# A change to a kernel

A Trainium2 kernel in Tile for eight cores. Each change is traced through the code before it is run; then its result is given, and at the end why.

## The inputs

From the reference program:

~~~python
kernel_name = 'mk_adj_resnorm_d4_adj_512_c9a5fb'
~~~

The reference program's inputs, by name, type and shape, before any split over the cores:

~~~text
x: bfloat16 [2708, 512]
adj: bfloat16 [2708, 2708]
L0_gnn_Wks: bfloat16 [8, 512, 64]
L0_gnn_Wqs: bfloat16 [8, 512, 64]
L0_gnn_Wvs: bfloat16 [8, 512, 64]
L0_gnn_Wo: bfloat16 [8, 64, 512]
L1_gnn_W: bfloat16 [512, 512]
L1_gnn_b: bfloat16 [512]
L2_gnn_weight: bfloat16 [512, 512]
L2_gnn_bias: bfloat16 [512]
L2_gnn_node_w: bfloat16 [512, 1]
L2_gnn_edge_w: bfloat16 [512, 512]
L3_gnn_W: bfloat16 [512, 512]
L3_gnn_b: bfloat16 [512]
~~~

## The kernel

This version passes the check below. Parts that the changes do not touch are left out, as marked.

~~~python
import concourse.bass as bass
from concourse import mybir
from concourse.libnrt import PhysicalAddress, get_dma_mask_from_physical, logical_to_physical_core_id
from contextlib import ExitStack
BF = mybir.dt.bfloat16
F32 = mybir.dt.float32
AF = mybir.ActivationFunctionType
ALU = mybir.AluOpType
AX = mybir.AxisListType
N = 2708
D = 512
NC = 8
RQ = 340
RS = 352
NT = 22
QT = [(0, 0, 128), (1, 128, 128), (2, 256, 84)]
WQKV = ["L0_gnn_Wks", "L0_gnn_Wqs", "L0_gnn_Wvs"]
RG = [list(range(NC))]
EPS = 1e-5
M0, M1, M2 = list(range(0, 8)), list(range(8, 16)), list(range(16, 22))
GROUPS = {
    128: [[0, 1, 2, 3], [4, 5, 6, 7], [8, 9, 10, 11], [12, 13, 14, 15], [16, 17, 18, 19], [20, 21]],
    84: [list(range(0, 6)), list(range(6, 12)), list(range(12, 18)), list(range(18, 22))],
}
def input_shard_spec():
    return {}
class K:
    pass
def after(g, dma, name):
    g.tc.add_manual_dep(dma.ins, name, mybir.DependencyInfo(mybir.DependencyClass.Sync, mybir.DependencyReason.DATA))
def load_first(g):
    nc, ins, cst = g.nc, g.ins, g.cst
# ... lines 33 to 36 left out
    g.x = cst.tile([128, 3, D], BF, name="x_own")
    g.wqkv = g.big.tile([128, 3, 8, 4, 64], BF, name="wqkv", tag="pT")
# ... lines 39 to 42 left out
    g.adj = g.big.tile([128, 3, NC, RS], BF, name="adj_own", tag="rows", bufs=2)
# ... lines 44 to 48 left out
def load_w(g, i, key, h0, h1, eng=None):
    return (eng or g.nc.sync).dma_start(out=g.wqkv[:, i, h0:h1].rearrange("p h k c -> p h (k c)"), in_=g.ins[key][h0:h1].rearrange("h (p k) c -> p h (k c)", k=4))
def load_adj(g, t):
    nc, adj = g.nc, g.ins["adj"]
    qt, q0, sz = QT[t]
    return (nc.sync.dma_start(out=g.adj[0:sz, qt, 0:7, 0:RQ], in_=adj[bass.ds(g.start + q0, sz), 0:7 * RQ].rearrange("q (r c) -> q r c", c=RQ)),
            nc.sync.dma_start(out=g.adj[0:sz, qt, 7, 12:RQ], in_=adj[bass.ds(g.start + q0, sz), 7 * RQ:N]))
def load_second(g, name):
    ds = [load_w(g, 2, WQKV[2], 2, 8), *load_adj(g, 1), *load_adj(g, 2),
          load_w(g, 0, "L0_gnn_Wks", 4, 8), load_w(g, 1, "L0_gnn_Wqs", 4, 8)]
    for d in ds:
        after(g, d, name)
def load_third(g, name):
    nc, ins, cst = g.nc, g.ins, g.cst
    def w512(key, tag, bufs=1, src=None):
        t = cst.tile([128, 4, D], BF, name="w_" + key, tag=tag, bufs=bufs)
        src = ins[key] if src is None else src
        after(g, nc.sync.dma_start(out=t[:], in_=src.rearrange("(k p) o -> p k o", p=128)), name)
        return t
    g.wo = w512("wo", "wo", src=ins["L0_gnn_Wo"].rearrange("h k o -> (h k) o"))
    g.w1 = w512("L1_gnn_W", "wraw", 2)
    g.w3 = w512("L3_gnn_W", "wraw", 2)
    g.e = w512("L2_gnn_edge_w", "w_e")
    g.load_w2 = lambda: w512("L2_gnn_weight", "wraw", 2)
    def row(key, src):
        t = cst.tile([128, D], BF, name=key)
        after(g, nc.sync.dma_start(out=t[:], in_=src.to_broadcast([128, D])), name)
        return t
    g.b1 = row("b1", ins["L1_gnn_b"][:].unsqueeze(0))
    g.b3 = row("b3", ins["L3_gnn_b"][:].unsqueeze(0))
    g.b2 = row("b2", ins["L2_gnn_bias"][:].unsqueeze(0))
    g.nw = row("nw", ins["L2_gnn_node_w"].rearrange("d o -> o d"))
def load_diagonal(g):
    g.diag = g.work.tile([128, 6, 128], BF, name="diag", tag="adj_rem", bufs=2)
    for qt, q0, sz in QT:
        g.nc.sync.dma_start(out=g.diag[0:sz, qt, 0:sz], in_=g.ins["adj"][bass.ds(g.start + q0, sz), bass.ds(g.start + q0, sz)])
def constants(g):
    nc, cst = g.nc, g.cst
    nc.scalar.preload_act_table_set("natural_log_exp_and_others")
    g.idf = cst.tile([128, 128], F32, name="idf")
    nc.gpsimd.memset(g.idf[:], 0.0)
    nc.gpsimd.affine_select(out=g.idf[:], in_=g.idf[:], compare_op=ALU.not_equal, fill=1.0, base=0, pattern=[[-1, 128]], channel_multiplier=1)
    g.idb = cst.tile([128, 128], BF, name="idb")
    nc.vector.tensor_copy(out=g.idb[:], in_=g.idf[:])
    g.eps = cst.tile([128, 1], F32, name="eps")
    nc.gpsimd.memset(g.eps[:], EPS)
    g.ones_f = cst.tile([128, 128], F32, name="ones_f")
    nc.gpsimd.memset(g.ones_f[:], 1.0)
    g.ones_b = cst.tile([128, 128], BF, name="ones_b")
    nc.gpsimd.memset(g.ones_b[:], 1.0)
    g.rden = cst.tile([128, 3, 8], F32, name="rden")
    nc.gpsimd.memset(g.rden[:], 1.0)
    g.dinv = cst.tile([128, 3], F32, name="dinv")
    nc.gpsimd.memset(g.dinv[:], 1.0)
def psum_b(g, dt=F32):
    n = 512 if dt == F32 else 1024
    if g.ps2 is None:
        return g.psb.tile([128, n], dt, name="pB", tag="B")
    return g.ps2.tile([128, n], dt, name="pW", tag="W", bufs=2)
def psum_c(g, dt=F32):
    return g.ps2.tile([128, 512 if dt == F32 else 1024], dt, name="pC", tag="C", bufs=6)
def psum_a(g, dt=F32):
    return g.psa.tile([128, 2, 512 if dt == F32 else 1024], dt, name="pA", tag="A")
def psum_1(g, dt=F32):
    g.turn1 = (g.turn1 + 1) % 5
    if g.turn1 < 3:
        return psum_a(g, dt)[:, 0]
    return g.psb.tile([128, 512 if dt == F32 else 1024], dt, name="pB", tag="BO"[g.turn1 - 3])
def pack_shared(eng, rem, t):
    eng(out=rem.rearrange("p a (r b) -> p a r b", b=16), in_=t[:, :, 256:RS].rearrange("p r (a b) -> p a r b", b=16))
def adj_pack(g, t):
    qt, q0, sz = QT[t]
    rem = g.work.tile([128, 6, 128], BF, name="adj_rem", tag="adj_rem", bufs=2)
    pack_shared(g.nc.vector.tensor_copy, rem[0:sz], g.adj[0:sz, qt])
    return rem
def adj_transpose(g, t, rem, mts, ps, copies):
    nc = g.nc
    qt, q0, sz = QT[t]
    for i, mt in enumerate(mts):
        src = g.adj[0:sz, qt, mt % 8, (mt // 8) * 128:(mt // 8) * 128 + 128] if mt < 16 else rem[0:sz, mt - 16, :]
        nc.tensor.transpose(ps[:, i, 0:sz], src, g.idb[0:sz, 0:sz])
    n = len(mts) // len(copies)
    for c, eng in enumerate(copies):
        eng(out=g.adjT[:, mts[0] + c * n:mts[0] + c * n + n, q0:q0 + sz], in_=ps[:, c * n:c * n + n, 0:sz])
def sum_tile(g, part, mT, t, m0=0, m1=NT):
    qt, q0, sz = QT[t]
    with g.nc.allow_low_precision("sums of bf16 terms are made in fp32 and rounded once"):
        g.nc.vector.tensor_reduce(out=part[:, q0:q0 + sz], in_=mT[:, m0:m1, q0:q0 + sz].rearrange("p m q -> p q m"), axis=AX.X, op=ALU.add)
def sum_rows(g, out, part, more=None):
    nc = g.nc
    ps = psum_c(g)
    for t, (qt, q0, sz) in enumerate(QT):
        nc.tensor.matmul(ps[0:sz, qt:qt + 1], lhsT=part[:, q0:q0 + sz], rhs=g.ones_b[:, 0:1], start=True, stop=(more is None or t == 2), skip_group_check=True)
        if more is not None and t < 2:
            nc.tensor.matmul(ps[0:sz, qt:qt + 1], lhsT=more[:, q0:q0 + sz], rhs=g.ones_b[:, 0:1], start=False, stop=True, skip_group_check=True)
    for sz, a, b in ((128, 0, 2), (84, 2, 3)):
        nc.vector.tensor_copy(out=out[0:sz, a:b], in_=ps[0:sz, a:b])
def root_degrees(g):
    nc, cst = g.nc, g.cst
    g.degeps = cst.tile([128, 3], F32, name="degeps")
    g.droot = cst.tile([128, 3], F32, name="droot")
    nc.gpsimd.tensor_scalar(out=g.degeps[:], in0=g.dinv[:], scalar1=EPS, scalar2=None, op0=ALU.mult)
    nc.scalar.activation(out=g.droot[:], in_=g.dinv[:], func=AF.Ln)
    nc.scalar.activation(out=g.dinv[:], in_=g.droot[:], func=AF.Exp, scale=-0.5)
    nc.scalar.activation(out=g.droot[:], in_=g.droot[:], func=AF.Exp, scale=0.5)
def root_diagonals(g):
    nc = g.nc
    d = g.work.tile([128, 6, 128], BF, name="droot_diag", tag="adj_rem", bufs=2)
    g.ddiag = d
    f = g.ys.tile([128, D], F32, name="droot_full", tag="y")[:, 0:128]
    nc.gpsimd.tensor_scalar(out=f, in0=g.idf[:], scalar1=g.droot[:, 2:3], scalar2=None, op0=ALU.mult)
    nc.gpsimd.tensor_copy(out=d[:, 0], in_=f)
    nc.gpsimd.tensor_tensor(out=d[:, 1], in0=f, in1=d[:, 0], op=ALU.subtract)
def add_identity(g, op):
    nc = g.nc
    for t in range(2):
        own = g.adjT[:, bass.ds(g.pid_v + 8 * t, 1), 128 * t:128 * t + 128]
        nc.vector.tensor_tensor(out=own, in0=own, in1=g.idb[:].unsqueeze(1), op=op)
def transpose_weight(g, w, wt, k, ps=None, eng=None):
    nc = g.nc
    ps = psum_b(g, BF) if ps is None else ps
    for ot in range(4):
        nc.tensor.transpose(ps[:, ot * 128:ot * 128 + 128], w[:, ot, k * 128:k * 128 + 128], g.idb[:])
    (eng or nc.vector.tensor_copy)(out=wt[:, k, :], in_=ps[:, 0:512])
def edge_norm(g):
    nc, cst = g.nc, g.cst
    sq = g.work.tile([128, 6, 128], BF, name="edge_sq", tag="k_rem", bufs=2)
    rows = cst.tile([128, 4], F32, name="edge_rows")
    g.negc = cst.tile([128, 1], F32, name="negc")
    for k in range(4):
        nc.scalar.activation(out=sq[:, 0:4, :].rearrange("p a b -> p (a b)"), in_=g.e[:, k, :], func=AF.Square, accum_out=rows[:, k:k + 1])
    ps = psum_c(g)
    nc.tensor.matmul(ps[:, 0:4], lhsT=g.ones_f[:], rhs=rows[:], start=True, stop=True)
    nc.vector.tensor_reduce(out=g.negc[:], in_=ps[:, 0:4], axis=AX.X, op=ALU.add)
    nc.vector.tensor_scalar(out=g.negc[:], in0=g.negc[:], scalar1=-1.0, scalar2=None, op0=ALU.mult)
def fast_ok(g):
    nc = g.nc
    w = g.work.tile([128, 2 * RS], F32, name="ok_work", tag="k_own")
# ... lines 187 to 193 left out
    for qt, q0, sz in QT:
        nc.vector.scalar_tensor_tensor(out=junk[0:sz, 0:sz], in0=g.diag[0:sz, qt, 0:sz], scalar=1.0, in1=g.idb[0:sz, 0:sz], op0=ALU.mult, op1=ALU.mult, accum_out=v[0:sz, 27 + qt:28 + qt])
    nc.vector.tensor_tensor(out=lo, in0=v, in1=lo, op=ALU.is_ge)
    nc.vector.tensor_tensor(out=hi, in0=v, in1=hi, op=ALU.is_le)
    nc.vector.tensor_tensor(out=lo, in0=lo, in1=hi, op=ALU.mult)
    nc.vector.tensor_reduce(out=ok, in_=lo, axis=AX.X, op=ALU.min)
    return ok
def count_bad(g):
    nc = g.nc
    ps = psum_b(g)
    nc.tensor.matmul(ps[0:1, 0:NC], lhsT=g.ones_f[:, 0:1], rhs=g.okall[:, :, 0], start=True, stop=True)
    n = g.small.tile([1, 1], F32, name="n_ok", tag="n_ok", bufs=1)
    nc.vector.tensor_reduce(out=n[:], in_=ps[0:1, 0:NC], axis=AX.X, op=ALU.add)
    g.flag = g.cst.tile([1, 1], mybir.dt.int32, name="flag")
    nc.vector.tensor_scalar(out=g.flag[:], in0=n[:], scalar1=128.0 * NC - 0.5, scalar2=None, op0=ALU.is_lt)
def ln_moments(g, y, sz):
    nc, small = g.nc, g.small
    st = small.tile([128, 6], F32, name="bn", tag="bn")
    mv = small.tile([128, 2], F32, name="mv", tag="mv")
    nc.vector.bn_stats(out=st[0:sz], in_=y[0:sz, :])
    nc.vector.bn_aggr(out=mv[0:sz], in_=st[0:sz])
    return mv
def ln_scale(g, mv, sz, eps=None):
    nc = g.nc
    eps = g.eps[0:sz] if eps is None else eps
    rs = g.small.tile([128, 1], F32, name="rs", tag="rs")
    nc.scalar.activation(out=rs[0:sz], in_=mv[0:sz, 1:2], func=AF.Ln, bias=eps)
    nc.scalar.activation(out=rs[0:sz], in_=rs[0:sz], func=AF.Exp, scale=-0.5)
    return rs
def ln_stats(g, y, sz):
    mv = ln_moments(g, y, sz)
    return mv, ln_scale(g, mv, sz)
def normal(eng, out, y, mv, rs, sz):
    eng.tensor_scalar(out=out, in0=y[0:sz, :], scalar1=mv[0:sz, 0:1], scalar2=rs[0:sz], op0=ALU.subtract, op1=ALU.mult)
def normal_act(g, out, y, mv, rs, sz):
    nc = g.nc
    nm = g.small.tile([128, 1], F32, name="nm", tag="nm")
    nc.vector.scalar_tensor_tensor(out=nm[0:sz], in0=mv[0:sz, 0:1], scalar=-1.0, in1=rs[0:sz], op0=ALU.mult, op1=ALU.mult)
    nc.scalar.activation(out=out, in_=y[0:sz, :], func=AF.Identity, scale=rs[0:sz], bias=nm[0:sz])
def send_row_tile(cc, sems, dst, src, t):
    if t == 2:
        cc.remote_dma_broadcast_einops(dst[:, 16:22, :], src[0:96, 2, :], remote_sem=sems[3], repeat="R (a b) f -> S (R b) a f", sizes={"a": 6, "b": 16})
        cc.wait_inc(sems[3], 16, acquire=[dst[:, 16:22, :]])
    elif t == 1:
        cc.remote_dma_broadcast_einops(dst[:, 8:16, :], src[:, 1, :], remote_sem=sems[2], repeat="R p f -> S p R f")
        cc.wait_inc(sems[2], 16, acquire=[dst[:, 8:16, :]])
    else:
        for h in range(2):
            cc.remote_dma_broadcast_einops(dst[:, 0:8, 256 * h:256 * h + 256], src[:, 0, 256 * h:256 * h + 256], remote_sem=sems[h], repeat="R p f -> S p R f")
            cc.wait_inc(sems[h], 16, acquire=[dst[:, 0:8, 256 * h:256 * h + 256]])
def row_tile(g, name, tag):
    t = g.rows.tile([128, 3, D], BF, name=name, tag=tag)
    g.nc.gpsimd.memset(t[64:96, 2, :], 0.0)
    return t
def attention(g):
    nc, tc, cst, work = g.nc, g.tc, g.cst, g.work
    wk, wq, wv = g.wqkv[:, 0], g.wqkv[:, 1], g.wqkv[:, 2]
    xT = work.tile([128, 4, RQ], BF, name="xT", tag="xT")
# ... lines 252 to 257 left out
    kown = work.tile([128, 4, RS], BF, name="k_own", tag="k_own")
    nc.gpsimd.memset(kown[:, :, RQ:RS], 0.0)
    q = work.tile([128, 4, RQ], BF, name="q_own", tag="q_own")
    vown = work.tile([128, 4, 2, 130], BF, name="v_own", tag="vown")
    vsh = work.tile([128, 4, 130], BF, name="v_shared", tag="vsh")
# ... lines 263 to 265 left out
    kall = [g.kh.tile([128, NC, RS], BF, name="k_all%d" % j, tag="kh%d" % j) for j in range(4)]
    vbuf = g.big.tile([128, NT * 520], BF, name="v_all", tag="rows", bufs=2)
# ... lines 268 to 271 left out
    def proj_qk(j, w, ps):
        for k in range(4):
            for h in range(2):
                nc.tensor.matmul(ps[64 * h:64 * h + 64, 0:RQ], lhsT=w[:, 2 * j + h, k, :], rhs=xT[:, k, :], start=(k == 0), stop=(k == 3))
    def proj_v(t, j0, j1, ps, eng):
        qt, q0, sz = QT[t]
        n = (j1 - j0) * 128
        for k in range(4):
            nc.tensor.matmul(ps[0:sz, 0:n], lhsT=xT[:, k, q0:q0 + sz], rhs=wv[:, 2 * j0:2 * j1, k, :], start=(k == 0), stop=(k == 3))
        dst = vsh[0:sz, j0:j1] if qt == 2 else vown[:, j0:j1, qt, :]
        return eng(out=dst.rearrange("p j (h c) -> p j h c", c=65)[:, :, :, 0:64], in_=ps[0:sz, 0:n].rearrange("p (j h c) -> p j h c", h=2, c=64))
    col = ExitStack()
    cc = col.enter_context(tc.collective(replica_groups=RG, shared_outs=[k[:] for k in kall] + [vbuf[:]], sems=11))
    def send_k(j):
        cc.remote_dma_broadcast_einops(kall[j][:], kown[:, j, :], remote_sem=cc.sems[j], repeat="R p f -> S p R f")
        cc.wait_inc(cc.sems[j], 16, acquire=[kall[j][:]])
    def send_v(j):
        cc.remote_dma_broadcast_einops(vall[:, j], vown[:, j], remote_sem=cc.sems[4 + j], repeat="R p t f -> S p R t f")
        cc.wait_inc(cc.sems[4 + j], 16, acquire=[vall[:, j]])
    def send_vsh(dst, src, sem):
        cc.remote_dma_broadcast_einops(dst, src, remote_sem=sem, repeat="R (a b) f -> S (R b) a f", sizes={"a": 6, "b": 16})
        cc.wait_inc(sem, 16, acquire=[dst])
    def pack_k(j):
        krem[j] = work.tile([128, 6, 128], BF, name="k_rem", tag="k_rem", bufs=2)
        pack_shared(nc.gpsimd.tensor_copy, krem[j][:], kall[j])
    ps = psum_1(g)
    proj_qk(0, wk, ps)
    nc.scalar.copy(out=kown[:, 0, 0:RQ], in_=ps[:, 0:RQ])
    send_k(0)
    ps = psum_1(g)
    proj_qk(0, wq, ps)
    nc.vector.tensor_copy(out=q[:, 0, :], in_=ps[:, 0:RQ])
    for t in range(3):
        ev = proj_v(t, 0, 1, psum_1(g), nc.vector.tensor_copy if t == 1 else nc.scalar.copy)
    send_v(0)
    send_vsh(vallsh0, vsh[0:96, 0, :], cc.sems[8])
    load_second(g, ev.ins.name)
    g.adjT = cst.tile([128, NT, RQ], BF, name="adjT")
    rem = adj_pack(g, 0)
    for mts, engs in ((M0, [nc.scalar.copy, nc.vector.tensor_copy]), (M1, [nc.scalar.copy, nc.vector.tensor_copy]), (M2, [nc.vector.tensor_copy])):
        adj_transpose(g, 0, rem, mts, psum_1(g, BF).rearrange("p (i c) -> p i c", c=128), engs)
    oT = work.tile([128, 4, RQ], BF, name="oT", tag="oT")
    order = [(j, t) for j in (0, 1) for t in range(3)] + [(j, t) for t in range(3) for j in (2, 3)]
    steps = [(j, t, gi) for j, t in order for gi in range(len(GROUPS[QT[t][2]]))]
    pt = {}
    ocur = {}
    def scores(j, t, gi):
        qt, q0, sz = QT[t]
        mts = GROUPS[sz][gi]
        s = psum_a(g)
        for i, mt in enumerate(mts):
            kc = kall[j][:, mt % 8, (mt // 8) * 128:(mt // 8) * 128 + 128] if mt < 16 else krem[j][:, mt - 16, :]
            for h in range(2):
                nc.tensor.matmul(s[:, h, i * sz:i * sz + sz], lhsT=kc[64 * h:64 * h + 64], rhs=q[64 * h:64 * h + 64, j, q0:q0 + sz], start=True, stop=True)
        n = len(mts)
        p = g.pp.tile([128, 2, 512], BF, name="p", tag="p")
        nc.scalar.activation(out=p[:, :, 0:n * sz], in_=s[:, :, 0:n * sz], func=AF.Exp, scale=0.125)
        pt[j, t, gi] = p
    def mask(j, t, gi, eng=None):
        qt, q0, sz = QT[t]
        mts = GROUPS[sz][gi]
        n = len(mts)
        eng = nc.vector if eng is None else eng
        pv = pt[j, t, gi][:, :, 0:n * sz].rearrange("p h (i q) -> p h i q", q=sz)
        eng.tensor_tensor(out=pv, in0=pv, in1=g.adjT[:, mts[0]:mts[0] + n, q0:q0 + sz].unsqueeze(1).to_broadcast([128, 2, n, sz]), op=ALU.mult)
    def values(j, mt, h):
        if mt < 16:
            return vall[:, j, mt % 8, mt // 8, 65 * h:65 * h + 65]
        if j == 0:
            return vallsh0[:, mt - 16, 65 * h:65 * h + 65]
        return vallsh[:, mt - 16, (2 * j - 2 + h) * 65:(2 * j - 2 + h) * 65 + 65]
    def av(d, j, t, gi):
        qt, q0, sz = QT[t]
        gs = GROUPS[sz]
        if gi == 0:
            ocur[0] = psum_a(g)[:, 0] if (j, t) == (3, 2) else g.psb.tile([128, 512], F32, name="o", tag="O")
        o = ocur[0]
        p = pt.pop((j, t, gi))
        for i, mt in enumerate(gs[gi]):
            for h in range(2):
                nc.tensor.matmul(o[0:sz, 65 * h:65 * h + 65], lhsT=p[:, h, i * sz:i * sz + sz], rhs=values(j, mt, h), start=(mt == 0 and h == 0), stop=(mt == NT - 1 and h == 1), skip_group_check=True)
        if gi == len(gs) - 1:
            normalise(d, j, t, o)
    pre, post, ons = [], [], []
    def normalise(d, j, t, o):
        qt, q0, sz = QT[t]
        ov = work.tile([128, 2, 65], F32, name="o_sb", tag="o_sb", bufs=2)
        rc = g.rden[:, qt, 2 * j:2 * j + 2]
        on = work.tile([128, 2, 64], BF, name="on", tag="on", bufs=4)
        nc.vector.tensor_copy(out=ov[0:sz].rearrange("p h c -> p (h c)"), in_=o[0:sz, 0:130])
        nc.vector.reciprocal(out=rc[0:sz], in_=ov[0:sz, :, 64])
        nc.vector.tensor_tensor(out=on[0:sz], in0=ov[0:sz, :, 0:64], in1=rc[0:sz].unsqueeze(2).to_broadcast([sz, 2, 64]), op=ALU.mult)
        ons.append((t, on))
        if j < 2 and t < 2 or j == 2:
            return
        done = list(ons)
        ons.clear()
        def finish():
            ps = psum_b(g, BF)
            for i, (u, tile) in enumerate(done):
                _, u0, us = QT[u]
                c0 = u0 if j < 2 else 128 * i
                nc.tensor.transpose(ps[:, c0:c0 + us], tile[0:us].rearrange("p h c -> p (h c)"), g.idb[0:us, 0:us])
            if j < 2:
                nc.vector.tensor_copy(out=oT[:, j, :], in_=ps[:, 0:RQ])
            else:
                nc.vector.tensor_copy(out=oT[:, 2:4, q0:q0 + sz], in_=ps[:, 0:256].rearrange("p (j c) -> p j c", c=128)[:, :, 0:sz])
        if j < 3:
            pre.append((d + 2, finish))
        else:
            post.append((d + 1, finish))
        if j == 3:
            st = {}
            def project():
                ps = psum_b(g)
                for i in range(4):
                    nc.tensor.matmul(ps[0:sz, :], lhsT=oT[:, i, q0:q0 + sz], rhs=g.wo[:, i, :], start=(i == 0), stop=(i == 3))
                y = g.ys.tile([128, D], F32, name="y", tag="y")
                nc.vector.tensor_tensor(out=y[0:sz, :], in0=ps[0:sz, :], in1=g.x[0:sz, qt, :], op=ALU.add)
                st["y"] = y
                st["mv"] = ln_moments(g, y, sz)
            def scale():
                st["rs"] = ln_scale(g, st["mv"], sz)
            def send():
                normal(nc.vector, g.x1b[0:sz, qt, :], st["y"], st["mv"], st["rs"], sz)
                send_row_tile(g.cc1, g.cc1.sems, g.x1all, g.x1b, t)
                if t < 2:
                    normal(nc.gpsimd, g.x1f[0:sz, qt, :], st["y"], st["mv"], st["rs"], sz)
                else:
                    normal_act(g, g.x1f[0:sz, qt, :], st["y"], st["mv"], st["rs"], sz)
            pre.append((d + 2, project))
            post.extend([(d + 2, scale), (d + 3, send)])
    def run_k(j):
        ps = psum_b(g)
        proj_qk(j, wk, ps)
        nc.vector.tensor_copy(out=kown[:, j, 0:RQ], in_=ps[:, 0:RQ])
    def run_q(j):
        ps = psum_b(g)
        proj_qk(j, wq, ps)
        nc.vector.tensor_copy(out=q[:, j, :], in_=ps[:, 0:RQ])
    def degree(t):
        qt, q0, sz = QT[t]
        if t == 0:
            g.degs = work.tile([128, 3, RS], BF, name="degrees", tag="k_own")
        a = g.adj[0:sz, qt]
        for n in (4, 2):
            nc.gpsimd.tensor_tensor(out=a[:, 0:n], in0=a[:, 0:n], in1=a[:, n:2 * n], op=ALU.add)
        nc.gpsimd.tensor_tensor(out=g.degs[0:sz, qt], in0=a[:, 0], in1=a[:, 1], op=ALU.add)
    rems = {}
    def run_adj(t, mts):
        if mts[0] == 0:
            rems[t] = adj_pack(g, t)
        ps = psum_b(g, BF)[:].rearrange("p (i c) -> p i c", c=128)
        adj_transpose(g, t, rems[t], mts, ps, [nc.vector.tensor_copy])
    def run_v(t, j0, j1):
        return proj_v(t, j0, j1, psum_b(g), nc.vector.tensor_copy)
    def run_v1():
        ps = psum_b(g)
        for t, (qt, q0, sz) in enumerate(QT):
            for k in range(4):
                nc.tensor.matmul(ps[0:sz, 128 * t:128 * t + 128], lhsT=xT[:, k, q0:q0 + sz], rhs=wv[:, 2:4, k, :], start=(k == 0), stop=(k == 3), skip_group_check=True)
        ev = nc.vector.tensor_copy(out=vown[:, 1].rearrange("p t (h c) -> p t h c", c=65)[:, :, :, 0:64], in_=ps[:, 0:256].rearrange("p (t h c) -> p t h c", h=2, c=64))
        nc.vector.tensor_copy(out=vsh[0:84, 1].rearrange("p (h c) -> p h c", c=65)[:, :, 0:64], in_=ps[0:84, 256:384].rearrange("p (h c) -> p h c", c=64))
        send_v(1)
        send_vsh_pairs(1, 2, cc.sems[9])
        return ev
    def send_vsh_pairs(j0, j1, sem):
        send_vsh(vallsh[:, :, 130 * j0 - 130:130 * j1 - 130], vsh[0:96, j0:j1, :].rearrange("p j c -> p (j c)"), sem)
    def open_x1():
        col.close()
        g.x1f = g.rows.tile([128, 3, D], F32, name="x1f", tag="xf")
        g.x1b = row_tile(g, "x1b", "xb")
        g.x1all = g.big.tile([128, NT, D], BF, name="x1_all", tag="rows", bufs=2)
        g.col1 = ExitStack()
        g.cc1 = g.col1.enter_context(tc.collective(replica_groups=RG, shared_outs=[g.x1all[:]], sems=4))
    g.w1T = cst.tile([128, 4, D], BF, name="w1T")
    g.w3T = cst.tile([128, 4, D], BF, name="w3T")
    jobs = {
        0: [lambda: run_k(1), lambda: send_k(1)], 1: [lambda: run_q(1)], 2: [lambda: load_third(g, run_v1().ins.name)],
        3: [lambda: run_adj(1, M0)], 4: [lambda: run_adj(1, M1)], 5: [lambda: run_adj(1, M2)],
        6: [lambda: run_adj(2, M0)], 7: [lambda: run_adj(2, M1)], 8: [lambda: run_adj(2, M2), lambda: pack_k(1)],
        9: [lambda: run_k(2), lambda: send_k(2)], 10: [lambda: run_q(2), lambda: load_diagonal(g)],
        11: [lambda: run_k(3), lambda: send_k(3)], 12: [lambda: run_q(3)],
        13: [lambda: run_v(0, 2, 4), lambda: degree(0)], 14: [lambda: run_v(1, 2, 4), lambda: send_v(2), lambda: send_v(3)],
        15: [lambda: run_v(2, 2, 4), lambda: send_vsh_pairs(2, 4, cc.sems[10]), lambda: pack_k(2), lambda: degree(1)],
        16: [lambda: pack_k(3), lambda: degree(2), open_x1],
        17: [lambda: nc.gpsimd.tensor_scalar(out=g.b1[:], in0=g.b1[:], scalar1=1.0 / 128, scalar2=None, op0=ALU.mult)],
    }
    more = [lambda k=k: transpose_weight(g, g.w1, g.w1T, k) for k in range(4)]
    for d, job in zip((17, 18, 19, 21), more):
        jobs.setdefault(d, []).append(job)
    pack_k(0)
    nav, masked = 0, set()
    for n in range(0, len(steps) + 6, 2):
        d = n // 2
        if n < len(steps):
            scores(*steps[n])
            scores(*steps[n + 1])
        while pre and pre[0][0] <= d:
            pre.pop(0)[1]()
        lag = 6
        while nav < min(n + 2 - lag, len(steps)):
            av(d, *steps[nav])
            nav += 1
        for job in jobs.get(d, ()):
            job()
        while post and post[0][0] <= d:
            post.pop(0)[1]()
        for i in range(n - 2, n if n + 2 < len(steps) else n + 2):
            if 0 <= i < len(steps) and steps[i] not in masked:
                masked.add(steps[i])
                mask(*steps[i], nc.gpsimd if i in (5, 9, 12, 15) else None)
    return [p[2] for p in sorted([(d, 0, f) for d, f in pre] + [(d, 1, f) for d, f in post], key=lambda p: p[0:2])]
class Aggregate:
    def __init__(self, g, rows, rhs, own=None):
        self.g, self.rows, self.rhs, self.own = g, rows, rhs, own
        self.acc = [psum_c(g) for _ in range(4)]
        self.out = g.work.tile([128, 4, RQ], BF, name="aggT", tag="aggT")
    def first(self, hooks={}, c0=0, c1=RQ, part=(0, 1, 2, 3)):
        nc = self.g.nc
        for f in part:
            for mt in range(8):
                for hook in hooks.get(8 * f + mt, ()):
                    hook()
                nc.tensor.matmul(self.acc[f][:, c0:c1], lhsT=self.rows[:, mt, f * 128:f * 128 + 128], rhs=self.rhs[:, mt, c0:c1],
                                 start=(mt == 0 and c0 == 0), stop=False, skip_group_check=True)
    def second(self, t, hooks={}):
        nc = self.g.nc
        qt, q0, sz = QT[t]
        for f in range(4):
            for mt in range(8, 16):
                for hook in hooks.get(8 * f + mt - 8, ()):
                    hook()
                nc.tensor.matmul(self.acc[f][:, q0:q0 + sz], lhsT=self.rows[:, mt, f * 128:f * 128 + 128], rhs=self.rhs[:, mt, q0:q0 + sz],
                                 start=False, stop=False, skip_group_check=True)
    def tail(self, t, part=(0, 1, 2, 3)):
        nc = self.g.nc
        qt, q0, sz = QT[t]
        for f in part:
            a = self.acc[f][:, q0:q0 + sz]
            if self.own is not None and t == 2:
                nc.tensor.matmul(a, lhsT=self.own[0:sz, qt, f * 128:f * 128 + 128], rhs=self.g.idb[0:sz, 0:sz], start=False, stop=False, skip_group_check=True)
            for mt in range(16, 22):
                nc.tensor.matmul(a, lhsT=self.rows[:, mt, f * 128:f * 128 + 128], rhs=self.rhs[:, mt, q0:q0 + sz],
                                 start=False, stop=(mt == 21 and t == 2), skip_group_check=True)
            nc.scalar.copy(out=self.out[:, f, q0:q0 + sz], in_=a)
    def start_linear(self, bias):
        ps = psum_b(self.g)
        self.g.nc.tensor.matmul(ps[:], lhsT=self.g.ones_b[:], rhs=bias[:], start=True, stop=False, skip_group_check=True)
        return ps
    def linear(self, t, w, ps=None):
        g, nc = self.g, self.g.nc
        qt, q0, sz = QT[t]
        first = ps is None
        ps = psum_b(g) if first else ps
        for k in range(4):
            nc.tensor.matmul(ps[0:sz, :], lhsT=self.out[:, k, q0:q0 + sz], rhs=w[:, k, :], start=(k == 0 and first), stop=(k == 3), skip_group_check=not first)
        return ps
class Edges:
    def __init__(self, g):
        self.g = g
        self.pT = g.big.tile([128, NT, RQ], BF, name="pT", tag="pT")
    def scores(self, mts, q0, qn):
        g, nc = self.g, self.g.nc
        s = psum_c(g)
        n = len(mts)
        for i, mt in enumerate(mts):
            for k in range(4):
                lhs = g.h[mt // 8][:, mt % 8, k, :] if mt < 16 else self.rem[:, k, mt - 16, :]
                nc.tensor.matmul(s[:, i * qn:i * qn + qn], lhsT=lhs, rhs=g.hq[:, k, q0:q0 + qn], start=(k == 0), stop=(k == 3), skip_group_check=True)
        sl = self.pT[:, mts[0]:mts[0] + n, q0:q0 + qn]
        nc.scalar.activation(out=sl, in_=s[:, 0:n * qn].rearrange("p (i q) -> p i q", q=qn), func=AF.Exp, bias=g.negc[:])
        nc.vector.tensor_tensor(out=sl, in0=sl, in1=g.adjT[:, mts[0]:mts[0] + n, q0:q0 + qn], op=ALU.mult)
    def early(self, i):
        if not self.g.safe:
            self.scores(list(range(4 * (i % 2), 4 * (i % 2) + 4)), 128 * (i // 2), 128)
    def rest(self, sm):
        g, nc = self.g, self.g.nc
        self.rem = g.kh.tile([128, 4, 6, 128], BF, name="h_rem", tag="kh3")
        self.part = g.ys.tile([128, 2 * D], BF, name="row_part", tag="y")
        self.more = g.ys.tile([128, 2 * D], BF, name="row_more", tag="y")
        for t, q0 in ((0, 0), (1, 128)):
            self.scores([8, 9, 10, 11], q0, 128)
            self.scores([12, 13, 14, 15], q0, 128)
            if t == 0:
                for k in range(4):
                    nc.vector.tensor_copy(out=self.rem[:, k].rearrange("p a (r b) -> p a r b", b=16), in_=g.h[2][:, :, k, :].rearrange("p r (a b) -> p a r b", b=16))
            sum_tile(g, self.part, self.pT, t, 0, 16)
        next(sm)
        for m0, m1 in ((0, 6), (6, 12), (12, 18), (18, 22)):
            self.scores(list(range(m0, m1)), 256, 84)
        sum_tile(g, self.part, self.pT, 2)
        for t, q0 in ((0, 0), (1, 128)):
            self.scores([16, 17, 18, 19], q0, 128)
            self.scores([20, 21], q0, 128)
            sum_tile(g, self.more, self.pT, t, 16, 22)
def layer1(g, hooks):
    nc, tc, work = g.nc, g.tc, g.work
    ag = Aggregate(g, g.x1all, g.adjT)
    g.x2f = g.rows.tile([128, 3, D], F32, name="x2f", tag="xf")
    g.x2b = row_tile(g, "x2b", "xb")
    g.x2all = g.big.tile([128, NT, D], BF, name="x2_all", tag="rows", bufs=2)
    g.h = [g.kh.tile([128, NC, 4, 128 if t < 2 else 96], BF, name="h_all%d" % t, tag="kh%d" % t) for t in range(3)]
    hown = work.tile([128, 2, 4, 128], BF, name="h_own", tag="vown")
    hownr = work.tile([128, 4, 96], BF, name="h_own_r", tag="vsh")
    nc.gpsimd.memset(hownr[:, :, 84:96], 0.0)
    g.hq = work.tile([128, 4, RQ], BF, name="hq", tag="xT")
    g.z = work.tile([128, 3], F32, name="z")
    g.zall = work.tile([128, NC, 3], F32, name="z_all")
    nc.gpsimd.memset(g.z[:], -1e30)
    x2T = {}
    ln = {}
    def moments(t, ps):
        qt, q0, sz = QT[t]
        y = g.ys.tile([128, D], F32, name="y", tag="y")
        nc.vector.scalar_tensor_tensor(out=y[0:sz, :], in0=ps[0:sz, :], scalar=0.0, in1=g.x1f[0:sz, qt, :], op0=ALU.max, op1=ALU.add)
        mv = ln_moments(g, y, sz)
        ln[t] = y, mv, ln_scale(g, mv, sz)
    def norm(t):
        qt, q0, sz = QT[t]
        normal(nc.vector, g.x2b[0:sz, qt, :], *ln[t], sz)
        normal(nc.gpsimd, g.x2f[0:sz, qt, :], *ln[t], sz)
    def transpose(t):
        qt, q0, sz = QT[t]
        pt = psum_b(g, BF)
        for k in range(4):
            nc.tensor.transpose(pt[:, k * 128:k * 128 + sz], g.x2b[0:sz, qt, k * 128:k * 128 + 128], g.idb[0:sz, 0:sz])
        x2T[t] = work.tile([128, 4, 128], BF, name="x2T", tag="x2T", bufs=2)
        nc.scalar.copy(out=x2T[t][:, :, 0:sz], in_=pt[:, 0:512].rearrange("p (k c) -> p k c", c=128)[:, :, 0:sz])
    def edge(t):
        qt, q0, sz = QT[t]
        ps = psum_b(g)
        for d in range(4):
            for k in range(4):
                nc.tensor.matmul(ps[:, d * 128:d * 128 + sz], lhsT=g.e[:, k, d * 128:d * 128 + 128], rhs=x2T[t][:, k, 0:sz], start=(k == 0), stop=(k == 3), skip_group_check=True)
        src = ps[:].rearrange("p (k c) -> p k c", c=128)[:, :, 0:sz]
        if t == 2:
            nc.scalar.copy(out=hownr[:, :, 0:sz], in_=src)
            cc.remote_dma_broadcast_einops(g.h[2][:], hownr[:], remote_sem=cc.sems[2], repeat="R p k f -> S p R k f")
            cc.wait_inc(cc.sems[2], 16, acquire=[g.h[2][:]])
            nc.vector.tensor_copy(out=g.hq[:, :, q0:q0 + sz], in_=hownr[:, :, 0:sz])
        else:
            nc.scalar.copy(out=hown[:, t], in_=src)
            cc.remote_dma_broadcast_einops(g.h[t][:], hown[:, t], remote_sem=cc.sems[t], repeat="R p k f -> S p R k f")
            cc.wait_inc(cc.sems[t], 16, acquire=[g.h[t][:]])
            nc.vector.tensor_copy(out=g.hq[:, :, q0:q0 + sz], in_=hown[:, t])
    def w3(k):
        transpose_weight(g, g.w3, g.w3T, k, psum_c(g, BF), nc.vector.tensor_copy if k < 2 else nc.scalar.copy)
    at = (0, 14, 19, 20, 21)
    hooks = {i: [h] for i, h in zip(at[-len(hooks):], hooks)} if hooks else {}
    if not g.safe:
        def degrees():
            for sz, a, b in ((128, 0, 2), (84, 2, 3)):
                nc.vector.tensor_reduce(out=g.dinv[0:sz, a:b], in_=g.degs[0:sz, a:b], axis=AX.X, op=ALU.add)
                nc.vector.tensor_scalar(out=g.dinv[0:sz, a:b], in0=g.dinv[0:sz, a:b], scalar1=1.0, scalar2=None, op0=ALU.add)
        hooks[24] = [degrees]
    ag.first(hooks, 0, 256)
    g.col1.close()
    col = ExitStack()
    cc = col.enter_context(tc.collective(replica_groups=RG, shared_outs=[g.x2all[:], g.zall[:]] + [h[:] for h in g.h], sems=8))
    ag.second(0)
    ag.second(1)
    ps0 = ag.start_linear(g.b1)
    ag.tail(0)
    ag.first({}, 256, RQ, (0, 1))
    moments(0, ag.linear(0, g.w1T, ps0))
    ag.first({}, 256, RQ, (2, 3))
    ps1 = ag.start_linear(g.b1)
    if not g.safe:
        root_degrees(g)
    ag.tail(1)
    norm(0)
    ag.second(2, {8: [lambda: moments(1, ag.linear(1, g.w1T, ps1)), lambda: transpose(0)]})
    edge(0)
    ag.tail(2)
    norm(1)
    ps2 = ag.start_linear(g.b1)
    moments(2, ag.linear(2, g.w1T, ps2))
    w3(0)
    transpose(1)
    w3(1)
    w3(2)
    if not g.safe:
        edge_norm(g)
    edge(1)
    norm(2)
    w3(3)
    g.edges = Edges(g)
    g.edges.early(0)
    transpose(2)
    g.edges.early(1)
    edge(2)
    g.edges.early(2)
    g.edges.early(3)
    tmp = g.ys.tile([128, D], F32, name="ztmp", tag="y")
    for qt, q0, sz in QT:
        nc.vector.scalar_tensor_tensor(out=tmp[0:sz], in0=g.x2f[0:sz, qt, :], scalar=1.0, in1=g.nw[0:sz, :], op0=ALU.mult, op1=ALU.mult, accum_out=g.z[0:sz, qt:qt + 1])
    cc.remote_dma_broadcast_einops(g.zall[:], g.z[:], remote_sem=cc.sems[7], repeat="R p t -> S p R t")
    cc.wait_inc(cc.sems[7], 16, acquire=[g.zall[:]])
    for t in range(3):
        send_row_tile(cc, cc.sems[3:7], g.x2all, g.x2b, t)
    col.close()
def node_softmax(g):
    nc, work, small, z, zall = g.nc, g.work, g.small, g.z, g.zall
    zf = zall[:].rearrange("p r t -> p (r t)")
    g.na = na = work.tile([128, 3], F32, name="na")
    nc.vector.memset(zall[0:12, 7, 0:1], -1e30)
    mx = small.tile([128, 1], F32, name="zmx", tag="zmx", bufs=1)
    nc.vector.tensor_reduce(out=mx[:], in_=zf, axis=AX.X, op=ALU.max)
    yield
    ps = psum_b(g)
    nc.tensor.transpose(ps[0:1, 0:128], mx[:], g.idf[:])
    m1 = small.tile([1, 1], F32, name="zm1", tag="zm1", bufs=1)
    nc.vector.tensor_reduce(out=m1[:], in_=ps[0:1, 0:128], axis=AX.X, op=ALU.max, negate=True)
    yield
    ps2 = psum_b(g)
    nc.tensor.matmul(ps2[:, 0:1], lhsT=g.ones_f[0:1, :], rhs=m1[:], start=True, stop=True)
    nm = small.tile([128, 1], F32, name="znm", tag="znm", bufs=1)
    nc.vector.tensor_copy(out=nm[:], in_=ps2[:, 0:1])
    ez = work.tile([128, NC * 3], F32, name="ez")
    sm = small.tile([128, 1], F32, name="zsm", tag="zsm", bufs=1)
    nc.scalar.activation(out=ez[:], in_=zf, func=AF.Exp, bias=nm[:], accum_out=sm[:])
    nc.scalar.activation(out=na[:], in_=z[:], func=AF.Exp, bias=nm[:])
    yield
    ps3 = psum_b(g)
    nc.tensor.matmul(ps3[:, 0:1], lhsT=g.ones_f[:], rhs=sm[:], start=True, stop=True)
    rz = small.tile([128, 1], F32, name="zrz", tag="zrz", bufs=1)
    nc.vector.reciprocal(out=rz[:], in_=ps3[:, 0:1])
    nc.vector.tensor_scalar(out=na[:], in0=na[:], scalar1=rz[:], scalar2=None, op0=ALU.mult)
    yield
def layer2(g):
    nc, tc, work = g.nc, g.tc, g.work
    g.w2 = g.load_w2()
    pT = g.edges.pT
    sm = node_softmax(g)
    if g.safe:
        safe_edges(g, pT)
        next(sm)
        part, more = g.ys.tile([128, 2 * D], BF, name="row_part", tag="y"), None
        for t in range(3):
            sum_tile(g, part, pT, t)
    else:
        g.edges.rest(sm)
        part, more = g.edges.part, g.edges.more
    ag = Aggregate(g, g.x2all, pT)
    ag.first({28: [lambda: next(sm)]}, 0, 256)
    ag.second(0)
    r = g.small.tile([128, 3], F32, name="r2", tag="r2")
    def row_scale():
        g.rs2 = g.cst.tile([128, 3], F32, name="rs2")
        nc.gpsimd.memset(g.rs2[:], 1.0)
        sum_rows(g, g.rs2, part, more)
        for sz, a, b in ((128, 0, 2), (84, 2, 3)):
            if g.safe:
                nc.vector.tensor_scalar(out=g.rs2[0:sz, a:b], in0=g.rs2[0:sz, a:b], scalar1=1e-30, scalar2=None, op0=ALU.max)
            nc.vector.reciprocal(out=r[0:sz, a:b], in_=g.rs2[0:sz, a:b])
            nc.vector.tensor_tensor(out=r[0:sz, a:b], in0=r[0:sz, a:b], in1=g.na[0:sz, a:b], op=ALU.mult)
    xb2 = g.rows.tile([128, 3, D], F32, name="xb2", tag="xf")
    for qt, q0, sz in QT:
        nc.gpsimd.tensor_tensor(out=xb2[0:sz, qt, :], in0=g.x2f[0:sz, qt, :], in1=g.b2[0:sz, :], op=ALU.add)
    g.x3f = g.rows.tile([128, 3, D], F32, name="x3f", tag="xf")
    g.y3b = row_tile(g, "y3b", "xb")
    if not g.safe:
        g.okall = g.work.tile([128, 2 * RQ], F32, name="ok_all", tag="q_own")[:, 0:NC].unsqueeze(2)
    g.y3all = g.big.tile([128, NT, D], BF, name="y3_all", tag="rows", bufs=2)
    col = ExitStack()
    cc = col.enter_context(tc.collective(replica_groups=RG, shared_outs=[g.y3all[:]], sems=4))
    ln = {}
    def moments(t, ps):
        qt, q0, sz = QT[t]
        y = g.ys.tile([128, D], F32, name="y", tag="y")
        nc.vector.scalar_tensor_tensor(out=y[0:sz, :], in0=ps[0:sz, :], scalar=r[0:sz, qt:qt + 1], in1=xb2[0:sz, qt, :], op0=ALU.mult, op1=ALU.add)
        mv = ln_moments(g, y, sz)
        ln[t] = y, mv, ln_scale(g, mv, sz)
    root_diagonals(g)
    def norm(t):
        qt, q0, sz = QT[t]
        y, mv, rs = ln[t]
        rd = g.small.tile([128, 1], F32, name="rd", tag="rd")
        nc.vector.tensor_tensor(out=rd[0:sz], in0=rs[0:sz], in1=g.dinv[0:sz, qt:qt + 1], op=ALU.mult)
        normal(nc.vector, g.y3b[0:sz, qt, :], y, mv, rd, sz)
        send_row_tile(cc, cc.sems, g.y3all, g.y3b, t)
        rq = g.small.tile([128, 1], F32, name="rq", tag="rq")
        nc.vector.tensor_tensor(out=rq[0:sz], in0=rs[0:sz], in1=g.droot[0:sz, qt:qt + 1], op=ALU.mult)
        normal_act(g, g.x3f[0:sz, qt, :], y, mv, rq, sz)
    ag.tail(0)
    ag.second(1, {0: [lambda: next(sm)], 24: [lambda: next(sm)]})
    row_scale()
    add_identity(g, ALU.add)
    moments(0, ag.linear(0, g.w2))
    ag.tail(1)
    norm(0)
    ag.first({}, 256, RQ)
    moments(1, ag.linear(1, g.w2))
    ag.second(2)
    norm(1)
    ag.tail(2)
    moments(2, ag.linear(2, g.w2))
    norm(2)
    if not g.safe:
        g.ok = fast_ok(g)
    col.close()
def layer3(g):
    nc, tc = g.nc, g.tc
    ag = Aggregate(g, g.y3all, g.adjT, own=g.y3b)
    fin = g.rows.tile([128, 3, D], BF, name="fin", tag="xb")
    out = g.outs[0]
    fall = g.big.tile([128, 3, NC, D], BF, name="fin_all", tag="rows", bufs=2)
    col = ExitStack()
    cc = col.enter_context(tc.collective(replica_groups=RG, shared_outs=[fall[:]] + ([] if g.safe else [g.okall]), sems=4))
    if not g.safe:
        cc.remote_dma_broadcast_einops(g.okall, g.ok, remote_sem=cc.sems[3], repeat="R p f -> S p R f")
        cc.wait_inc(cc.sems[3], 16, acquire=[g.okall])
    ln = {}
    def moments(t, ps):
        qt, q0, sz = QT[t]
        y = g.ys.tile([128, D], F32, name="y", tag="y")
        nc.vector.scalar_tensor_tensor(out=y[0:sz, :], in0=g.b3[0:sz, :], scalar=g.droot[0:sz, qt:qt + 1], in1=ps[0:sz, :], op0=ALU.mult, op1=ALU.add)
        nc.vector.scalar_tensor_tensor(out=y[0:sz, :], in0=y[0:sz, :], scalar=0.0, in1=g.x3f[0:sz, qt, :], op0=ALU.max, op1=ALU.add)
        mv = ln_moments(g, y, sz)
        ln[t] = y, mv, ln_scale(g, mv, sz, g.degeps[0:sz, qt:qt + 1])
    def last(t):
        qt, q0, sz = QT[t]
        y = g.ys.tile([128, D], F32, name="y", tag="y")
        st = g.small.tile([128, 2, 6], F32, name="bn2", tag="bn2", bufs=1)
        mv = g.small.tile([128, 2], F32, name="mv", tag="mv")
        halves = []
        for c in (0, 256):
            ps = psum_c(g)
            for i in range(2):
                nc.tensor.matmul(ps[0:sz, 0:256], lhsT=g.ddiag[0:sz, i, 0:sz], rhs=g.b3[0:sz, c:c + 256], start=(i == 0), stop=False)
            halves.append((c, ps))
        for i, (c, ps) in enumerate(halves):
            for k in range(4):
                nc.tensor.matmul(ps[0:sz, 0:256], lhsT=ag.out[:, k, q0:q0 + sz], rhs=g.w3T[:, k, c:c + 256], start=False, stop=(k == 3))
            nc.vector.scalar_tensor_tensor(out=y[0:sz, c:c + 256], in0=ps[0:sz, 0:256], scalar=0.0, in1=g.x3f[0:sz, qt, c:c + 256], op0=ALU.max, op1=ALU.add)
            nc.vector.bn_stats(out=st[0:sz, i], in_=y[0:sz, c:c + 256])
        nc.vector.bn_aggr(out=mv[0:sz], in_=st[0:sz])
# ... lines 810 to 827 left out
    def store(t):
        qt, q0, sz = QT[t]
        nc.sync.dma_start(out=out[0:7 * RQ, :].rearrange("(r q) f -> q r f", q=RQ)[q0:q0 + sz, :, :], in_=fall[0:sz, t, 0:7, :])
        p0 = 12 if t == 0 else 0
        nc.sync.dma_start(out=out[7 * RQ - 12 + q0 + p0:7 * RQ - 12 + q0 + sz, :], in_=fall[p0:sz, t, 7, :])
# ... lines 833 to 857 left out
def safe_attention(g):
    nc, tc, cst, work = g.nc, g.tc, g.cst, g.work
    bc = lambda k: g.ps2.tile([128, 512], F32, name="pC", tag="C", bufs=6)
    g.wqkv = g.big.tile([128, 3, 8, 4, 64], BF, name="wqkv_s", tag="pT")
# ... lines 862 to 864 left out
    xT = work.tile([128, 4, RQ], BF, name="xT_s", tag="xT")
# ... lines 866 to 870 left out
    kown = g.safe_pool.tile([128, NC, RS], BF, name="k_own_s", tag="p_s")[:, 0:4]
    nc.gpsimd.memset(kown[:, :, RQ:RS], 0.0)
    q = g.safe_pool.tile([128, 4, RQ], BF, name="q_own_s")
    vown = g.safe_pool.tile([128, NT * 128], BF, name="v_own_s", tag="pt_s")[:, 0:3 * D].rearrange("p (t f) -> p t f", f=D)
    nc.gpsimd.memset(vown[64:96, 2, :], 0.0)
    kall = [g.kh.tile([128, NC, RS], BF, name="k_all_s%d" % j, tag="kh%d" % j) for j in range(4)]
    vall = g.big.tile([128, NT, D], BF, name="v_all_s", tag="rows", bufs=2)
    col = ExitStack()
    cc = col.enter_context(tc.collective(replica_groups=RG, shared_outs=[k[:] for k in kall] + [vall[:]], sems=8))
# ... lines 880 to 887 left out
        cc.wait_inc(cc.sems[j], 16, acquire=[kall[j][:]])
# ... lines 889 to 896 left out
    g.x1f = g.rows.tile([128, 3, D], F32, name="x1f_s", tag="xf")
    g.x1b = row_tile(g, "x1b_s", "xb")
    on = g.safe_pool.tile([128, 8, 64], BF, name="on_s")
    for t in range(3):
        qt, q0, sz = QT[t]
        nm = safe_mask(g, t, True)
        for h in range(8):
            j, b = h // 2, 64 * (h % 2)
            pt = safe_rows(g, t, nm, 0.125, lambda ps, r: nc.tensor.matmul(
                ps[0:sz, 0:RS], lhsT=q[b:b + 64, j, q0:q0 + sz], rhs=kall[j][b:b + 64, r, :], start=True, stop=True))
            o = bc(0)
# ... lines 908 to 910 left out
            ov = g.small.tile([128, 65], F32, name="ov_s", tag="ov_s")
            nc.vector.tensor_copy(out=ov[0:sz], in_=o[0:sz, 0:65])
            rc = g.small.tile([128, 1], F32, name="rc_s", tag="rc_s")
            nc.vector.reciprocal(out=rc[0:sz], in_=ov[0:sz, 64:65])
            nc.vector.tensor_scalar(out=on[0:sz, h, :], in0=ov[0:sz, 0:64], scalar1=rc[0:sz], scalar2=None, op0=ALU.mult)
        oT = g.ys.tile([128, 4, 128], BF, name="oT_s", tag="y")
        ps = psum_b(g, BF)
# ... lines 918 to 923 left out
        y = g.ys.tile([128, D], F32, name="y", tag="y")
# ... lines 925 to 928 left out
    g.x1all = g.big.tile([128, NT, D], BF, name="x1_all_s", tag="rows", bufs=2)
    g.col1 = ExitStack()
    cc = g.col1.enter_context(tc.collective(replica_groups=RG, shared_outs=[g.x1all[:]], sems=4))
    for t in range(3):
        send_row_tile(cc, cc.sems, g.x1all, g.x1b, t)
def safe_mask(g, t, diagonal):
    nc, adj = g.nc, g.ins["adj"]
    qt, q0, sz = QT[t]
    nm = g.safe_pool.tile([128, NC, RS], BF, name="nm_s", tag="nm_s")
# ... lines 938 to 944 left out
    nc.vector.tensor_scalar(out=nm[0:sz], in0=nm[0:sz], scalar1=0.0, scalar2=None, op0=ALU.is_gt)
    nc.vector.tensor_scalar(out=nm[0:sz], in0=nm[0:sz], scalar1=1.0, scalar2=1e30, op0=ALU.subtract, op1=ALU.mult)
    return nm
def safe_rows(g, t, nm, scale, matmul):
    nc = g.nc
    qt, q0, sz = QT[t]
    s = g.safe_pool.tile([128, NC, RS], F32, name="s_s", tag="s_s")
# ... lines 952 to 956 left out
    mx = g.small.tile([128, 1], F32, name="mx_s", tag="mx_s")
    nc.vector.tensor_reduce(out=mx[0:sz], in_=flat, axis=AX.X, op=ALU.max)
    nc.vector.tensor_scalar(out=mx[0:sz], in0=mx[0:sz], scalar1=-scale, scalar2=None, op0=ALU.mult)
    p = g.safe_pool.tile([128, NC, RS], BF, name="p_s", tag="p_s")
    nc.scalar.activation(out=p[0:sz].rearrange("p r c -> p (r c)"), in_=flat, func=AF.Exp, scale=scale, bias=mx[0:sz])
    rem = g.work.tile([128, 6, 128], BF, name="p_rem_s", tag="adj_rem", bufs=2)
    pack_shared(nc.vector.tensor_copy, rem[0:sz], p[0:sz])
    pt = g.safe_pool.tile([128, NT, 128], BF, name="pt_s", tag="pt_s")
# ... lines 965 to 971 left out
def safe_edges(g, pT):
    nc = g.nc
    for t in range(3):
        qt, q0, sz = QT[t]
        def matmul(ps, r):
            for u, c0, n in ((0, 0, 128), (1, 128, 128), (2, 256, 96)):
                for k in range(4):
                    nc.tensor.matmul(ps[0:sz, c0:c0 + n], lhsT=g.hq[:, k, q0:q0 + sz], rhs=g.h[u][:, r, k, :], start=(k == 0), stop=(k == 3), skip_group_check=True)
        pt = safe_rows(g, t, safe_mask(g, t, False), 1.0, matmul)
        nc.vector.tensor_tensor(out=pT[:, :, q0:q0 + sz], in0=pt[:, :, 0:sz], in1=g.adjT[:, :, q0:q0 + sz], op=ALU.mult)
def pools(g, st, ys):
    for name, bufs in (("work", 1), ("big", 1), ("kh", 1), ("rows", 2), ("ys", ys), ("small", 3)):
        setattr(g, name, st.enter_context(g.tc.sbuf_pool(name=name, bufs=bufs)))
# ... lines 985 to 987 left out
    g.tc, g.nc, g.ins, g.outs = tc, nc, ins, outs
# ... lines 989 to 991 left out
        g.cst = en(tc.sbuf_pool(name="cst", bufs=1))
# ... lines 993 to 1020 left out
~~~

## The check

Each version is built for the chip and then run in the instruction-level simulator with its race detector on. The run must end, and the outputs must be finite and agree with the reference within bounds. A version can fail by a data race, a semaphore race, a deadlock, NaN or inf, wrong values, a read of memory that it has not written, or a refusal by the build. The simulator fills memory that was never written with NaN and refuses most reads of bytes that still belong to an earlier tile. Tile gives a tile its slot at its first write; tiles of one tag take their slots in the order in which the code first writes them, while other ready work may be reordered; a deadlock over slots is found when the kernel is built.

## Change 1, to the kernel above

~~~diff
--- before.py
+++ after.py
@@ -450,15 +450,15 @@
         0: [lambda: run_k(1), lambda: send_k(1)], 1: [lambda: run_q(1)], 2: [lambda: load_third(g, run_v1().ins.name)],
         3: [lambda: run_adj(1, M0)], 4: [lambda: run_adj(1, M1)], 5: [lambda: run_adj(1, M2)],
         6: [lambda: run_adj(2, M0)], 7: [lambda: run_adj(2, M1)], 8: [lambda: run_adj(2, M2), lambda: pack_k(1)],
-        9: [lambda: run_k(2), lambda: send_k(2)], 10: [lambda: run_q(2), lambda: load_diagonal(g)],
-        11: [lambda: run_k(3), lambda: send_k(3)], 12: [lambda: run_q(3)],
-        13: [lambda: run_v(0, 2, 4), lambda: degree(0)], 14: [lambda: run_v(1, 2, 4), lambda: send_v(2), lambda: send_v(3)],
-        15: [lambda: run_v(2, 2, 4), lambda: send_vsh_pairs(2, 4, cc.sems[10]), lambda: pack_k(2), lambda: degree(1)],
-        16: [lambda: pack_k(3), lambda: degree(2), open_x1],
-        17: [lambda: nc.gpsimd.tensor_scalar(out=g.b1[:], in0=g.b1[:], scalar1=1.0 / 128, scalar2=None, op0=ALU.mult)],
+        9: [lambda: run_k(2), lambda: send_k(2)], 11: [lambda: run_q(2), lambda: load_diagonal(g)],
+        12: [lambda: run_v(0, 2, 4)], 13: [lambda: run_v(1, 2, 4), lambda: send_v(2), lambda: send_v(3)],
+        14: [lambda: run_k(3), lambda: send_k(3), lambda: pack_k(2)],
+        15: [lambda: run_v(2, 2, 4), lambda: send_vsh_pairs(2, 4, cc.sems[10]), lambda: degree(0)], 16: [lambda: run_q(3), lambda: degree(1)],
+        17: [lambda: pack_k(3), lambda: degree(2), open_x1],
+        18: [lambda: nc.gpsimd.tensor_scalar(out=g.b1[:], in0=g.b1[:], scalar1=1.0 / 128, scalar2=None, op0=ALU.mult)],
     }
     more = [lambda k=k: transpose_weight(g, g.w1, g.w1T, k) for k in range(4)]
-    for d, job in zip((17, 18, 19, 21), more):
+    for d, job in zip((19, 22, 25, 27), more):
         jobs.setdefault(d, []).append(job)
     pack_k(0)
     nav, masked = 0, set()
@@ -658,10 +658,10 @@
     w3(3)
     g.edges = Edges(g)
     g.edges.early(0)
+    g.edges.early(1)
     transpose(2)
-    g.edges.early(1)
+    g.edges.early(2)
     edge(2)
-    g.edges.early(2)
     g.edges.early(3)
     tmp = g.ys.tile([128, D], F32, name="ztmp", tag="y")
     for qt, q0, sz in QT:
~~~

### Trace

**Step 1. The hunks.**
- Job table: `run_q(2)` and `load_diagonal` go from d=10 to 11. `run_v(0,2,4)` goes 13→12, and `run_v(1,2,4)` with `send_v(2)`, `send_v(3)` goes 14→13. `run_k(3)` and `send_k(3)` go 11→14, `pack_k(2)` 15→14, `run_q(3)` 12→16. `degree(0..2)` go 13,15,16→15,16,17. `pack_k(3)` and `open_x1` go 16→17, and the `b1` scaling 17→18. Touched, among others: tags k_own, k_rem, adj_rem, rows, xb; PSUM tag B; sems 3, 6, 7, 10.
- `more`: the transposes of w1 go from (17,18,19,21) to (19,22,25,27). Touched: tags B and wraw, `w1T`.
- layer1: `early(1)` now comes before `transpose(2)`, `early(2)` before `edge(2)`. Touched: PSUM tags C and W, `g.h`, `g.hq`, `pT`.

**Step 2. The timetable of the steps.** `GROUPS` has 6 entries for 128 and 4 for 84. The pairs j=0 and j=1 take 6+6+4 = 16 steps each, so indices 0–31. Then (2,0) is 32–37, (3,0) 38–43, (2,1) 44–49, (3,1) 50–55, (2,2) 56–59 and (3,2) 60–63. Two steps are scored per d, before the jobs of that d, so index i is scored at d = i//2. `av` runs index i once n−4 > i: index 32 at n=38, d=19. The loop `range(0, len(steps) + 6, 2)` ends at n=68, d=34, so every new job key (at most 27) is reached.

**Step 3. Are q and k of j=2 and j=3 written before their scores?** The first score of j=2 is index 32, d=16. `run_q(2)` runs at d=11, and `run_k(2)` with `send_k(2)` stays at 9. The first score of j=3 is index 38, d=19; `run_q(3)` runs at 16, and `send_k(3)` with its `acquire=[kall[j][:]]` at 14. The projections read `xT`, `wk` and `wq`. The next tile in xT's tag is `hq`, and in wqkv's tag `pT`, both first written in layer1, after these reads. Every read has its writer earlier in the code.

**Step 4. krem as a Python name and as slots.** `scores` reads `krem[j]` for mt ≥ 16, at gi=4 when t=0. For j=2 that is index 36, d=18, and `pack_k(2)` ran at 14. For j=3 it is index 42, d=21, and `pack_k(3)` ran at 17. Tag k_rem has bufs=2: krem[2] replaces krem[0], last read at index 15 (d=7); krem[3] replaces krem[1], last read at index 31 (d=15). Both last reads stand in the code before the new writes, so a release can always come.

**Step 5. The values.** `send_v(2)` and `send_v(3)` at 13 send `vown[:, j]`, whose q-tiles 0 and 1 come from `run_v(0,2,4)` at 12 and `run_v(1,2,4)` earlier in the same list of 13. The third tile goes to `vsh`; `run_v(2,2,4)` at 15 stands before `send_vsh_pairs(2, 4, cc.sems[10])`. First use of `vall[:, 2]` is d=19. `vallsh` for j=2 is first read at index 36, when n−4 ≥ 37, so n=42, d=21. Closed by the order within the lists.

**Step 6. Does `degrees` take kown's slot too early?** `degree(0)` makes `g.degs` under tag k_own, with work's bufs=1. The last user of `kown` is the send in `send_k(3)`. That was d=11 against 13; now it is 14 against 15. A `degree(0)` ahead of `send_k(3)` would be a slot cycle where that send queues behind it on GpSimd, since the slot could not be freed before a later use. It still stands after. The GpSimd work waits for the send to have read kown; that send needs `run_k(3)` on TensorE and VectorE, and neither of these waits for `degrees`. No cycle follows. `degree(0)` also precedes `degree(1)` and `degree(2)`, so `g.degs` exists for both.

**Step 7. In-place sums over `g.adj`.** `degree(t)` overwrites `a[:, 0:4]`. The other readers are `adj_pack` and `adj_transpose`, the last at `run_adj(2, M2)`, d=8. All `degree` calls are later, so `adjT` receives the original matrix. `load_diagonal` reads DRAM, not `g.adj`. Its tile, fourth in tag adj_rem (bufs=2), takes the slot of the pack for t=1, last read at d=5.

**Step 8. `open_x1` at 17.** `col.close()` follows every use of `cc`: the latest is `send_vsh_pairs` at 15. `x1all` is the third tile of tag rows (bufs=2) and takes adj's slot, whose last access is `degree(2)`, just before `open_x1` in the same list. Is `g.cc1` needed earlier? (3,0) ends with index 43, averaged at n=48, d=24; `send` is queued for d=27. `x1f` and `x1b` are used there as well. Ten values of d lie between.

**Step 9. Cross-core waits.** Every core runs the same table, and each `wait_inc` follows its own send. `pack_k(2)` on GpSimd needs `kall[2]`, sent at 9. `pack_k(3)` needs `kall[3]`, sent at 14. The readiness of `x1all` needs `degree(2)`, behind `pack_k(3)`. None of these sends depends on a later wait, so a loop among cores does not arise. Each send keeps its own semaphore: sems 3, 6, 7 and 10 are each used once. No shared count appears.

**Step 10. `w1` and `b1`.** `w1`'s slot in wraw goes to `load_w2()` in layer2. `b1` is scaled at 18 and read by `start_linear` in layer1. Tag B tiles are each evacuated by a VectorE copy right after their matmuls, so `finish` and `project` at the same d only take later turns.

**Step 11. The early edge scores.** `early(i)` uses mts `4*(i%2)`.. and q0 = `128*(i//2)`. `early(1)` is mts 4–7, q0=0; `early(2)` is mts 0–3, q0=128. Does `early(2)` before `edge(2)` read an unwritten `hq`? It reads `hq[:, :, 128:256]`, written by `edge(1)`, which stands before `norm(2)`. Both read `g.h[0]`, sent and acquired in `edge(0)`. `h[2]` and `rem` enter only in `rest`. `negc` comes from `edge_norm`, before `edge(1)`.

**Step 12. PSUM and queues there.** Each `scores` takes one tag C tile of six; the four accumulators had their last read in `ag.tail(2)`, and the w3 tiles are copied out at once. `transpose(2)` and `edge(2)` use tag W. TensorE now may wait for `h[0]` before sending `h[2]`, but `h[0]` of every core leaves in `edge(0)`, well ahead. `x2T[2]` takes x2T[0]'s slot, read by `edge(0)`. Two engines on one bank would need a shared tile, which Tile orders by the tile's dependencies, or a bank that passes to a later tile, whose writes wait for the earlier tile's users.

**Step 13. Weighing.** The hunks permute existing work without new operands, shapes or space. The left-out parts of `attention` (the `vall` views, `krem`'s creation) are not affected by the order. The riskiest new access is the write of `degrees` one job list after `send_k(3)`; the placement `14: [lambda: run_k(3), lambda: send_k(3), lambda: pack_k(2)]` before `degree(0)` at 15 closes it. The next is `early(2)` ahead of `edge(2)`, closed by `edge(1)` writing hq. The forecast is a pass.

Verdict before the run: it passes the check (chance of passing: 91 in 100).

### Result

The version passed the check.

## Why change 1 passed

A near version deadlocked:

~~~text
concourse.bass_interp.DeadlockException: Deadlock detected!
Tile w_L2_gnn_weight_2554 (needed by I-2555, InstDMACopy from kernel.py::66) is waiting for a slot of tag 'wraw' of pool 'cst' (bufs=2); all of that tag's slots are held by w_L1_gnn_W_420, w_L3_gnn_W_422.
Tile degrees_1007 (needed by I-1010, InstTensorTensor from kernel.py::419) is waiting for a slot of tag 'k_own' of pool 'work' (bufs=1); all of that tag's slots are held by k_own_208.
If the tiles on a line above must be live at the same time, raise bufs= for their tag or give some of them another tag.
[cut]
~~~

From that version to this one:

~~~diff
--- before.py
+++ after.py
@@ -452,8 +452,8 @@
         6: [lambda: run_adj(2, M0)], 7: [lambda: run_adj(2, M1)], 8: [lambda: run_adj(2, M2), lambda: pack_k(1)],
         9: [lambda: run_k(2), lambda: send_k(2)], 11: [lambda: run_q(2), lambda: load_diagonal(g)],
-        12: [lambda: run_v(0, 2, 4)], 13: [lambda: run_v(1, 2, 4), lambda: send_v(2), lambda: send_v(3), lambda: degree(0)],
-        14: [lambda: run_k(3), lambda: send_k(3), lambda: pack_k(2), lambda: degree(1)],
-        15: [lambda: run_v(2, 2, 4), lambda: send_vsh_pairs(2, 4, cc.sems[10])], 16: [lambda: run_q(3), lambda: degree(2)],
-        17: [lambda: pack_k(3), open_x1],
+        12: [lambda: run_v(0, 2, 4)], 13: [lambda: run_v(1, 2, 4), lambda: send_v(2), lambda: send_v(3)],
+        14: [lambda: run_k(3), lambda: send_k(3), lambda: pack_k(2)],
+        15: [lambda: run_v(2, 2, 4), lambda: send_vsh_pairs(2, 4, cc.sems[10]), lambda: degree(0)], 16: [lambda: run_q(3), lambda: degree(1)],
+        17: [lambda: pack_k(3), lambda: degree(2), open_x1],
         18: [lambda: nc.gpsimd.tensor_scalar(out=g.b1[:], in0=g.b1[:], scalar1=1.0 / 128, scalar2=None, op0=ALU.mult)],
     }
~~~

The place that could most easily break is the single slot of `k_own`. `kown` is read last by the send in `send_k(3)`, and `degree(0)` then puts `degrees` under `tag="k_own"` in `work`, whose `bufs` is 1. The line that keeps it right is `14: [lambda: run_k(3), lambda: send_k(3), lambda: pack_k(2)]`, which stands before `degree(0)` in list 15.

In the near version `degree(0)` closed list 13, while `run_k(3)` and `send_k(3)` stood in list 14. The message names exactly this: `degrees_1007`, needed by I-1010, waits for a slot "held by k_own_208". That slot could be freed only after accesses that the code places later. That the later accesses queue behind I-1010 is likely, since the message does not print the whole cycle. The `wraw` line is likely a consequence: `w_L2_gnn_weight_2554` is needed only in `layer2`, and the holder `w_L1_gnn_W_420` is last read before that.

The rule comes from the code's `bufs=1` and the message, with Tile's release of a tile after all of its accessors: where the predecessor's last use would queue behind it, the first write of a tile that reuses the only slot must stand in the code after that last use. In the kernel before the change, 11 for `send_k(3)` and 13 for `degree(0)` gave the same order.

On a chip. No chip run of this version is shown, and a pass in the simulator leaves that open.

The trace in hindsight. The forecast was right. Step 6 decided it: it tested `degree(0)` against `send_k(3)` and described the near version's fault without seeing it. Four steps contain false words. Step 7: "the last at `run_adj(2, M2)`, d=8"; for M2 `adj_transpose` reads only `rem`, so the last read of `g.adj` before the sums is in `run_adj(2, M1)`, d=7, and the conclusion holds. Step 8: "Ten values of d lie between"; from 17 to 27 nine lie between, 18 to 26. Step 10: "each evacuated by a VectorE copy"; `project` empties its tile with `tensor_tensor` and `op=ALU.add`. Step 12: "TensorE now may wait for `h[0]`"; before the change `early(0)` and `early(1)` already stood ahead of `edge(2)`. The result settles the slot order of `k_own`. Step 12's tag W rests on the left-out assignment of `g.ps2`.

To carry over. When jobs in a schedule table are moved, check for each tag with one slot that the next tile's first write still follows every use of the tile before it, the sends included.
